# On-chip memory layout of the table-building phase: allocation order of staging, weight-input, metadata and transposed-input buffers that share space with the message-passing phase

A Trainium2 kernel in raw Bass, reviewed for correctness before it was run.

## The reference

~~~python
import numpy as np
import jax
import jax.numpy as jnp
def _softmax(x, axis=-1):
    return jax.nn.softmax(x, axis=axis)
def _gelu(x):
    return jax.nn.gelu(x, approximate=True)
def _silu(x):
    return jax.nn.silu(x)
def _sigmoid(x):
    return jax.nn.sigmoid(x)
def _layernorm(x, axis=-1, eps=1e-05):
    m = jnp.mean(x, axis=axis, keepdims=True)
    v = jnp.var(x, axis=axis, keepdims=True)
    return (x - m) / jnp.sqrt(v + eps)
def _scatter_add(tgt, idx, src, axis=0):
    return tgt.at[idx].add(src)
def _segment_sum(src, seg, n):
    return jax.ops.segment_sum(src, seg, n)
kernel_name = 'mk_gnn_resnorm_d2_gnn_r32_b62c65'
def setup_inputs(seed: int=0):
    np.random.seed(seed)
    _w = jnp.asarray
    def _rec_inputs():
        import jax
        import jax.numpy as jnp
        _gk = jax.random.key(seed)
        x = -0.0003713 + 1 * jax.random.normal(jax.random.fold_in(_gk, 1), (3125, 256), jnp.float32)
        src = jax.random.randint(jax.random.fold_in(_gk, 2), (50000,), 0, 3125, jnp.int32)
        dst = jax.random.randint(jax.random.fold_in(_gk, 3), (50000,), 0, 3125, jnp.int32)
        _o = jnp.argsort(dst, stable=True)
        src = src[_o]
        dst = dst[_o]
        edge_type_16 = jax.random.randint(jax.random.fold_in(_gk, 12), (50000,), 0, 16, jnp.int32)
        edge_type_5 = jax.random.randint(jax.random.fold_in(_gk, 13), (50000,), 0, 5, jnp.int32)
        edge_weight1 = jax.random.uniform(jax.random.fold_in(_gk, 14), (50000, 1), jnp.float32, 0.0, 1)
        node_type_3 = jax.random.randint(jax.random.fold_in(_gk, 15), (3125,), 0, 3, jnp.int32)
        return (x, src, dst, edge_type_16, edge_type_5, edge_weight1, node_type_3)
    x, src, dst, edge_type_16, edge_type_5, edge_weight1, node_type_3 = _rec_inputs()
    def _L0_gnn_setup():
        import jax, jax.numpy as jnp
        import numpy as np
        N_NTYPES, N_ETYPES, H, D = (3, 5, 8, 32)
        N, E, C = (50000, 9375, 256)
        def typed_linear(x, W, types, n_types):
            out = jnp.zeros((x.shape[0], W.shape[-1]), x.dtype)
            for t in range(n_types):
                out = out + jnp.where((types == t)[:, None], x @ W[t], 0.0)
            return out
        key = jax.random.key(seed)
        ks = jax.random.split(key, 13)
        s_c = 1.0 / np.sqrt(C)
        s_d = 1.0 / np.sqrt(D)
        return {'x': jax.random.normal(ks[0], (N, C), jnp.float32), 'Wk': jax.random.normal(ks[1], (N_NTYPES, C, C), jnp.float32) * s_c, 'Wq': jax.random.normal(ks[2], (N_NTYPES, C, C), jnp.float32) * s_c, 'Wv': jax.random.normal(ks[3], (N_NTYPES, C, C), jnp.float32) * s_c, 'Ratt': jax.random.normal(ks[4], (N_ETYPES, H, D, D), jnp.float32) * s_d, 'Rmsg': jax.random.normal(ks[5], (N_ETYPES, H, D, D), jnp.float32) * s_d, 'pri': jax.random.uniform(ks[6], (N_ETYPES, H), jnp.float32), 'Wa': jax.random.normal(ks[7], (N_NTYPES, C, C), jnp.float32) * s_c, 'skip': jax.random.normal(ks[8], (N_NTYPES,), jnp.float32), 'src': jax.random.randint(ks[9], (E,), 0, N), 'dst': jax.random.randint(ks[10], (E,), 0, N), 'etype': jax.random.randint(ks[11], (E,), 0, N_ETYPES), 'ntype': jax.random.randint(ks[12], (N,), 0, N_NTYPES)}
    _L0_gnn_all = _L0_gnn_setup()
    _L0_gnn_in = {k: v for k, v in _L0_gnn_all.items() if k in ('Wk', 'Wq', 'Wv', 'Ratt', 'Rmsg', 'pri', 'Wa', 'skip')}
    del _L0_gnn_all
    def _L1_gnn_setup():
        import jax, jax.numpy as jnp
        import numpy as np
        N_NODES = 50000
        N_EDGES = 25000
        NUM_RELS = 16
        FEAT = 256
        OUT = 256
        key = jax.random.key(seed)
        ks = jax.random.split(key, 7)
        h = jax.random.normal(ks[0], (N_NODES, FEAT), dtype=jnp.float32)
        norm = jax.random.uniform(ks[1], (N_EDGES, 1), dtype=jnp.float32)
        weight = jax.random.normal(ks[2], (NUM_RELS, FEAT, OUT), dtype=jnp.float32) * 0.05
        gate_weight = jax.random.normal(ks[3], (NUM_RELS, FEAT, 1), dtype=jnp.float32) * 0.05
        src = jax.random.randint(ks[4], (N_EDGES,), 0, N_NODES)
        dst = jax.random.randint(ks[5], (N_EDGES,), 0, N_NODES)
        rel_type = jax.random.randint(ks[6], (N_EDGES,), 0, NUM_RELS)
        return {'h': h, 'norm': norm, 'weight': weight, 'gate_weight': gate_weight, 'src': src, 'dst': dst, 'rel_type': rel_type}
    _L1_gnn_all = _L1_gnn_setup()
    _L1_gnn_in = {k: v for k, v in _L1_gnn_all.items() if k in ('weight', 'gate_weight')}
    del _L1_gnn_all
    return {'x': x, 'src': src, 'dst': dst, 'edge_type_16': edge_type_16, 'edge_type_5': edge_type_5, 'edge_weight1': edge_weight1, 'node_type_3': node_type_3, 'L0_gnn_Wk': _L0_gnn_in['Wk'], 'L0_gnn_Wq': _L0_gnn_in['Wq'], 'L0_gnn_Wv': _L0_gnn_in['Wv'], 'L0_gnn_Ratt': _L0_gnn_in['Ratt'], 'L0_gnn_Rmsg': _L0_gnn_in['Rmsg'], 'L0_gnn_pri': _L0_gnn_in['pri'], 'L0_gnn_Wa': _L0_gnn_in['Wa'], 'L0_gnn_skip': _L0_gnn_in['skip'], 'L1_gnn_weight': _L1_gnn_in['weight'], 'L1_gnn_gate_weight': _L1_gnn_in['gate_weight']}
def reference(x, src, dst, edge_type_16, edge_type_5, edge_weight1, node_type_3, L0_gnn_Wk, L0_gnn_Wq, L0_gnn_Wv, L0_gnn_Ratt, L0_gnn_Rmsg, L0_gnn_pri, L0_gnn_Wa, L0_gnn_skip, L1_gnn_weight, L1_gnn_gate_weight):
    import jax
    import jax.numpy as jnp
    def _L0_gnn_ref(x, Wk, Wq, Wv, Ratt, Rmsg, pri, Wa, skip, src, dst, etype, ntype):
        import jax, jax.numpy as jnp
        import numpy as np
        N_NTYPES, N_ETYPES, H, D = (3, 5, 8, 32)
        N, E, C = (50000, 9375, 256)
        def typed_linear(x, W, types, n_types):
            out = jnp.zeros((x.shape[0], W.shape[-1]), x.dtype)
            for t in range(n_types):
                out = out + jnp.where((types == t)[:, None], x @ W[t], 0.0)
            return out
        n = x.shape[0]
        k = typed_linear(x, Wk, ntype, N_NTYPES).reshape(n, H, D)
        q = typed_linear(x, Wq, ntype, N_NTYPES).reshape(n, H, D)
        v = typed_linear(x, Wv, ntype, N_NTYPES).reshape(n, H, D)
        k_e = k[src]
        v_e = v[src]
        q_e = q[dst]
        kw = jnp.zeros_like(k_e)
        mv = jnp.zeros_like(v_e)
        for r in range(N_ETYPES):
            m = (etype == r)[:, None, None]
            kw = kw + jnp.where(m, jnp.einsum('ehd,hdf->ehf', k_e, Ratt[r]), 0.0)
            mv = mv + jnp.where(m, jnp.einsum('ehd,hdf->ehf', v_e, Rmsg[r]), 0.0)
        a = (kw * q_e).sum(-1) * pri[etype] / jnp.sqrt(jnp.asarray(D, x.dtype))
        amax = jax.ops.segment_max(a, dst, num_segments=n)
        ex = jnp.exp(a - amax[dst])
        denom = jax.ops.segment_sum(ex, dst, num_segments=n)
        attn = ex / denom[dst]
        h = jax.ops.segment_sum(mv * attn[..., None], dst, num_segments=n)
        h = h.reshape(n, H * D)
        h = typed_linear(h, Wa, ntype, N_NTYPES)
        alpha = jax.nn.sigmoid(skip)[ntype][:, None]
        return h * alpha + x * (1.0 - alpha)
    def _L1_gnn_ref(h, norm, weight, gate_weight, src, dst, rel_type):
        import jax, jax.numpy as jnp
        import numpy as np
        N_NODES = 50000
        N_EDGES = 25000
        NUM_RELS = 16
        FEAT = 256
        OUT = 256
        n_nodes = h.shape[0]
        all_msg = jnp.einsum('nf,rfo->rno', h, weight)
        msg = all_msg[rel_type, src] * norm
        all_gate = jnp.einsum('nf,rf->rn', h, gate_weight[..., 0])
        gate = jax.nn.sigmoid(all_gate[rel_type, src])[:, None]
        msg = msg * gate
        agg = jax.ops.segment_sum(msg, dst, num_segments=n_nodes)
        return jax.nn.relu(agg)
    x = _layernorm(x + _L0_gnn_ref(x, L0_gnn_Wk, L0_gnn_Wq, L0_gnn_Wv, L0_gnn_Ratt, L0_gnn_Rmsg, L0_gnn_pri, L0_gnn_Wa, L0_gnn_skip, src, dst, edge_type_5, node_type_3), axis=-1)
    x = _layernorm(x + _L1_gnn_ref(x, edge_weight1, L1_gnn_weight, L1_gnn_gate_weight, src, dst, edge_type_16), axis=-1)
    return x
_drawn_inputs = setup_inputs
def setup_inputs(seed=0):
    import zlib
    import numpy as np
    out = dict(_drawn_inputs(seed))
    spreads = {}
    factors = {}
    for name, (base, spread) in spreads.items():
        noise = np.random.default_rng([zlib.crc32(name.encode()), seed]).standard_normal(out[name].shape)
        drawn = base * np.exp(spread * noise) if base else spread * noise
        out[name] = jnp.asarray(drawn.astype(out[name].dtype))
    for name, factor in factors.items():
        out[name] = (out[name] * factor).astype(out[name].dtype)
    return out
~~~

## The kernel before

This version failed with a data race:

~~~text
RaceCondition: Single-core race (core 0)
WRITE(wr_r) without proper synchronization with prior op READ(tstage) that updates t_stored0 to 240, but this WRITE only waited on t_stored0 >= 224. The prior op is SDMA packets on HWDGE queue of SP (qSPDynamicHW) engines 0,1,2,3,4,5,6,7,8,9,10 (#79 on engine 0).
Prior Instruction I-181 :  SP DMACopy wait:S[t_dve]>=147 out=[dt.float32@kv_table_set+7434240:[[2560, 121], [1, 2560]]] in=[dt.float32@tstage_set:[[5120, 121], [1, 2560]]] queue=qSPDynamicHW mode=Copy oob_is_err=True cce_op=AluOpType.bypass single_packet=False ant_dge_precooked=True  update:S[t_stored0]+=16
Current Instruction I-6701 : DVE TensorTensor wait:S[wr_high]>=1 out=[dt.float32r@wr_r_set+8192:[[16384, 128], [1, 4096]]] in=[dt.float32@kv_set+8320:[[16640, 128], [1, 4096]], dt.float32@wr_r_set:[[16384, 128], [1, 4096]]] op=AluOpType.subtract  update:S[wr_low]++1
~~~

Parts that the change does not touch are left out, as marked.

~~~python
from contextlib import ExitStack
import concourse.bass as bass
from concourse import mybir
F32 = mybir.dt.float32
F32R = mybir.dt.float32r
I32 = mybir.dt.int32
ALU = mybir.AluOpType
ACT = mybir.ActivationFunctionType
AX = mybir.AxisListType
P = 128
C = 256
HALVES = C // P
H, D = 8, 32
NT, ET, RT = 3, 5, 16
N, E = 3125, 50000
NODES = 121
ROUNDS = -(-N // NODES)
U = 16
G, GU = 4, 4
ROUND_EDGES = P * U
EPAD = E + ROUND_EDGES
COUNT_COLS = -(-E // P)
FAR = 1 << 20
BIG = 1e30
ROW = 2 * C + H
SUPER = 4
STEPS = -(-ROUNDS // SUPER)
TILES = STEPS * SUPER
NPAD = TILES * NODES
EPS = 1e-5
CHUNKS = RT // 2
QB = U // 2 // 2
MB = CHUNKS // 2
META = STEPS - 1
EARLY = 4
LAST = ROUNDS // 2 - 1
PARTS = 4
WINDOWS = -(-E // ROUND_EDGES)
EDGES = WINDOWS * ROUND_EDGES
FIELDS = 6
LB = 4
TABS = 6
QUADS = (ROUNDS - 2) // LB
def take(eng, sem, value):
    eng.wait_ge(sem, value)
    eng.sem_clear(sem)
class Round:
    def __init__(self, eng, i, par, again=False):
        self.eng, self.i, self.par = eng, i, par
        self.tile = 2 * i + (par - ROUNDS if again else par)
        self.number = 2 * i + par
        self.done = 2 * i + (par + 1)
        self.before = 2 * i + (par - 1)
        self.first = isinstance(i, int) and self.number == 0
        self.final = isinstance(i, int) and self.number == ROUNDS - 1
    @property
    def older(self):
        return None if isinstance(self.i, int) and self.i == 0 else Round(self.eng, self.i - 1, self.par)
    def nth(self, n, k):
        return self.i * (2 * n) + (self.par * n + k)
    def loads(self, n):
        return self.i * (16 * n) + 16 * n
    def stores_before(self):
        return self.i * 32 + 16 * self.par
    def stores(self):
        return self.i * 32 + 16 * (self.par + 1)
    def last(self):
        return Round(self.eng, self.i, 0) if self.par else Round(self.eng, self.i - 1, 1)
    def next(self):
        return Round(self.eng, self.i, 1) if self.par == 0 else Round(self.eng, self.i + 1, 0)
class Turn:
    def __init__(self, eng, i, q):
        self.eng, self.i, self.q, self.par = eng, i, q, q % 2
        self.number = i * LB + (q - 2)
        self.done = i * LB + (q - 1)
        self.again = i * LB + (q - 5)
        self.used = i * 128 + (128 if q >= 2 else 0)
    @property
    def refills(self):
        return not (isinstance(self.i, int) and self.number < LB)
    def loads(self, n):
        return self.i * (32 * n) + 16 * n * (self.q // 2)
    def stores_before(self):
        return self.i * (16 * LB) + 16 * (self.q - 2)
    def ahead(self):
        return Turn(self.eng, self.i, self.q + 2) if self.q < 2 else Turn(self.eng, self.i + 1, self.q - 2)
def turns(eng, body):
    for q in (2, 3):
        body(Turn(eng, 0, q))
    for q in range(LB):
        body(Turn(eng, 1, q))
    with eng.Fori(2, QUADS) as i:
        for q in range(LB):
            body(Turn(eng, i, q))
    for q in range(LB):
        body(Turn(eng, QUADS, q))
def settle(eng, sem):
    eng.wait_ge(sem, 1)
def wait(eng, sem, value):
    if not (isinstance(value, int) and value <= 0):
        eng.wait_ge(sem, value)
def build(nc, x, nt_rows, rec, dst_lines, norm, dst_grid, Wk, Wq, Wv, Ratt, Rmsg, pri, Wa, skip, Wr, gate_w, out):
    ktab = nc.dram_tensor("kv_table", [ROUNDS * NODES * ET, 2 * C], F32).ap()
    qtab = nc.dram_tensor("query_table", [ROUNDS * NODES, 2 * C], F32).ap()
    x1tab = nc.dram_tensor("x1_table", [ROUNDS * NODES, C], F32).ap()
    mtab = nc.dram_tensor("message_table", [ROUNDS * NODES * RT, C], F32).ap()
    ktab_n = ktab.rearrange("(n r) c -> n (r c)", r=ET)
    mtab_n = mtab.rearrange("(n r) c -> n (r c)", r=RT)
    scores_d, maxima_d, weights_d = (nc.dram_tensor(n, [H, EDGES], F32).ap()
                                     for n in ("scores_all", "maxima_all", "weights_all"))
    ctx = ExitStack()
    with ctx:
        def sb(name, shape, dt=F32, life=ctx):
            return life.enter_context(nc.sbuf_tensor(name, shape, dt))
        def sem(name):
            return ctx.enter_context(nc.semaphore(name))
        def sems(name, n):
            return [sem(f"{name}{k}") for k in range(n)]
        norms = sb("norms", [P, ROUNDS, U])
        dstl = sb("dstl", [P, ROUNDS, U])
        edge_mask = sb("edge_mask", [P, ROUNDS, 2, U])
        reach = sb("reach", [P, ROUNDS, 2, U])
        ends = sb("ends", [P, ROUNDS, 2])
        rows = sb("rows", [P, 2, ROUNDS, U], I32)
        starts = sb("starts", [1, ROUNDS], I32)
        fill = sb("fill", [1, ROUNDS])
        most = sb("most", [1, 1])
        overfull = sb("overfull", [1, 1], I32)
        ones = sb("ones", [P, 1])
        ident = sb("ident", [P, P])
        ident_r = sb("ident_r", [P, P], F32R)
        iota_n = sb("iota_n", [P, NODES])
        base = sb("base", [P, ROUNDS])
        nmask = sb("nmask", [P, TILES, NT])
        calpha = sb("calpha", [P, ROUNDS, NT])
        keep = sb("keep", [P, ROUNDS])
        alpha = sb("alpha", [P, NT])
        gw = sb("gw", [P, HALVES, RT])
        gw_r = sb("gw_r", [P, 2, HALVES, RT], F32R)
        eps = sb("eps", [P, 1])
        unused = sb("unused", [P, 1])
        idx = sb("idx", [P, 2, U], I32)
        st6 = sb("st6", [P, 6])
        mv = sb("mv", [P, 2])
        sd = sb("sd", [P, 1])
        rstd = sb("rstd", [P, 1])
        den = sb("den", [P, H])
        rden = sb("rden", [P, H])
        gsum = sb("gsum", [P, 2, H])
        eg = sb("eg", [P, RT])
        eg1 = sb("eg1", [P, RT])
        gate = sb("gate", [P, 2, RT])
        SN = SUPER * NODES
        with ExitStack() as t_life:
            def tsb(name, shape, dt=F32):
                return sb(name, shape, dt, t_life)
            w_r = tsb("w_r", [P, 2, 3, NT, HALVES, C], F32R)
            grid_i = tsb("grid_i", [P, COUNT_COLS], I32)
            x_all = tsb("x_all", [NODES, TILES + SUPER, C])
            rel_r = tsb("rel_r", [P, 2, 2, HALVES, ET, P], F32R)
            xm = tsb("xm", [NODES, NT, SUPER, C])
            kvT_r = tsb("kvT_r", [P, 2, 2, HALVES, SN], F32R)
            with ExitStack() as first_life:
                w_in = sb("w_in", [P, 3, NT, HALVES, C], F32, first_life)
                rel = sb("rel", [P, 2, HALVES, ET, P], F32, first_life)
            tstage = tsb("tstage", [NODES, 2, ET, 2 * C])
            qstage_r = tsb("qstage_r", [NODES, SUPER, 2, C], F32R)
            recs = tsb("recs", [P, ROUNDS, U, FIELDS], I32)
            cell = tsb("cell", [P, 2, ROUNDS, U])
            grid_f = tsb("grid_f", [P, COUNT_COLS])
            grid_o = tsb("grid_o", [P, COUNT_COLS])
            cnt = tsb("cnt", [P, ROUNDS])
            pris = tsb("pris", [P, HALVES, ET])
            nt_i = tsb("nt_i", [P, TILES], I32)
            skips = tsb("skips", [P, NT])
            xmT_r = tsb("xmT_r", [P, 2, NT, HALVES, SN], F32R)
            same = tsb("same", [P, ROUNDS, 2, U])
            line = tsb("line", [P, 2, ROUNDS * U])
        with ExitStack() as l_life:
            def lsb(name, shape, dt=F32):
                return sb(name, shape, dt, l_life)
            xb = lsb("xb", [NODES, 2, C])
            x1 = lsb("x1", [NODES, 2, C])
            z = lsb("z", [NODES, C])
            kv = lsb("kv", [P, 2, U, ROW])
            with ExitStack() as m_life:
                def msb(name, shape, dt=F32):
                    return sb(name, shape, dt, m_life)
                wr_r = msb("wr_r", [P, 2, HALVES, RT, C], F32R)
                mstage = msb("mstage", [NODES, 2, RT // PARTS, C])
                wa = msb("wa", [P, NT, HALVES, C])
                onehot_r = msb("onehot_r", [P, 2, U, NODES], F32R)
                onehotT_r = msb("onehotT_r", [NODES, U, P], F32R)
                qb_r = msb("qb_r", [NODES, 2, 2, C], F32R)
                S = msb("S", [P, H, U])
                masks = msb("masks", [P, 2, H, U])
                m2 = masks
                FB = msb("FB", [P, 2, H, U])
                carry_room = msb("carry_room", [P, 4 * P])
                ends_in = carry_room[:H, 0:2 * P].rearrange("p (k n) -> p k n", k=2)
                carry = msb("carry", [H, 2, P + 1])
                hN = z
                hm = msb("hm", [NODES, NT, C])
                hmT = msb("hmT", [P, HALVES, NT, NODES])
                x1T_r = msb("x1T_r", [P, 2, 2, HALVES, NODES], F32R)
            onehot_w = lsb("onehot_w", [P, LB, U, NODES])
            mrows = kv[:, :, :, :].rearrange("p b u c -> p (b u c)")[:, 0:LB * U * C].rearrange(
                "p (b u c) -> p b u c", b=LB, u=U)
        wr = kv[:, 1, :, :].rearrange("p u c -> p (u c)")[:, 0:HALVES * RT * C].rearrange(
            "p (h r c) -> p h r c", h=HALVES, r=RT)
        g_rec_w = FB[:, :, :, :].rearrange("p k h u -> p (k h u)").bitcast(I32)[:, 0:U * FIELDS].rearrange(
            "p (u f) -> p u f", f=FIELDS)
        g_e = masks[:, 0, :, :]
        g_norm = masks[:, 0, 0, :]
        g_local = S[:, 0, :]
        g_acc = carry_room[:NODES, 0:C + H]
        g_lines = kv[:, :, :, :].rearrange("p b u c -> p (b u c)")
        RW = ROUND_EDGES
        g_val, g_mask, g_run = (g_lines[:H, k * (RW + 1):(k + 1) * (RW + 1)] for k in range(3))
        g_here, g_beside, g_score = (g_lines[:H, 3 * (RW + 1) + k * RW:3 * (RW + 1) + (k + 1) * RW] for k in range(3))
        g_here, g_beside = g_here.bitcast(I32), g_beside.bitcast(I32)
        bank = [ctx.enter_context(nc.psum_tensor(f"bank{k}", [P, 512], F32)) for k in range(8)]
        b_x1T = bank[5][:, C:C + HALVES * NODES]
        b_ends = bank[2][:H, 0:2 * P]
        b_gate = bank[5][:NODES, 0:RT]
        b_l = (bank[0], bank[1], bank[2], bank[4])
        b_qe, b_ohT, b_agg, b_tmp, b_out, b_m = bank[0:2], bank[2], bank[3], bank[4], bank[5], bank[6:8]
        ld_grid, ld_x, ld_wa, ld_wr, ld_gw, ld_rel, ld_small, ld_rec = (sem(n) for n in (
            "ld_grid", "ld_x", "ld_wa", "ld_wr", "ld_gw", "ld_rel", "ld_small", "ld_rec"))
        ld_types = sem("ld_types")
        ld_x0, ld_w, w_high, w_low = sem("ld_x0"), sems("ld_w", 3), sem("w_high"), sem("w_low")
        rel_high, rel_low, wr_high, wr_low, gw_high, gw_low = (sem(n) for n in (
            "rel_high", "rel_low", "wr_high", "wr_low", "gw_high", "gw_low"))
        const_ready, zeroed, rel_ready, ident_high = (sem(n) for n in (
            "const_ready", "zeroed", "rel_ready", "ident_high"))
        pool_step = sem("pool_step")
        counted = sem("counted")
        alpha_exp, grid_ready, meta_step = sem("alpha_exp"), sem("grid_ready"), sem("meta_step")
        cnt_summed, starts_ready, tables_over, mask_ready = (sem(n) for n in (
            "cnt_summed", "starts_ready", "tables_over", "mask_ready"))
        xm_ready, x_filled, x_high, x_low, t_filled, t_act, t_dve = (sem(n) for n in (
            "xm_ready", "x_filled", "x_high", "x_low", "t_filled", "t_act", "t_dve"))
        t_stored, q_stored = sems("t_stored", 2), sems("q_stored", 2)
        q_loaded, x_loaded = sems("q_loaded", 2), sems("x_loaded", 2)
        idx_ready, oh_ready = sems("idx_ready", 2), sem("oh_ready")
        kv_landed = [sems(f"kv_landed{p}_", G) for p in range(2)]
        ohT_filled, ohT_ready = sems("ohT_filled", G), sems("ohT_ready", G)
        qe_ready, qe_used = sems("qe_ready", 2), sems("qe_used", 2)
        scored, carry_ends = sem("scored"), sem("carry_ends")
        masks_ready, scanned, carryT, ends_turned, ends_kept = (sem(n) for n in (
            "masks_ready", "scanned", "carryT", "ends_turned", "ends_kept"))
        carried, backT, maxima_step, d_ready, ex_ready = (sem(n) for n in (
            "carried", "backT", "maxima_step", "d_ready", "ex_ready"))
        weighted = sems("weighted", G)
        agg_done, table_in = sem("agg_done"), sem("table_in")
        den_ready, rden_ready, hN_ready, hm_ready = (sem(n) for n in (
            "den_ready", "rden_ready", "hN_ready", "hm_ready"))
        hT_filled, hT_ready = sems("hT_filled", HALVES), sems("hT_ready", HALVES)
        wa_done, xs_ready, z_ready, st_ready, mv_ready, sd_ready, rstd_ready, x1_ready = (sem(n) for n in (
            "wa_done", "xs_ready", "z_ready", "st_ready", "mv_ready", "sd_ready", "rstd_ready", "x1_ready"))
        x1T_filled, x1T_high, x1T_low, gate_psum, eg_ready, eg1_ready, gate_ready = (sem(n) for n in (
            "x1T_filled", "x1T_high", "x1T_low", "gate_psum", "eg_ready", "eg1_ready", "gate_ready"))
        m_filled, m_evac = sems("m_filled", 2), sems("m_evac", 2)
        m_stored = sems("m_stored", PARTS)
        x1_stored = sem("x1_stored")
        l_oh, l_agg = sem("l_oh"), sem("l_agg")
        l_landed = [sems(f"l_landed{q}_", 2) for q in range(LB)]
        l_x = sems("l_x", 2)
        l_z, l_st, l_mv, l_sd, l_rstd, l_y = (sem(n) for n in (
            "l_z", "l_st", "l_mv", "l_sd", "l_rstd", "l_y"))
        l_out = sem("l_out")
        fill_ready, overfull_ready = sem("fill_ready"), sem("overfull_ready")
        g_in, g_idx, g_rows, g_landed, g_scored, g_stored, g_out, g_less, g_exp, g_weighted, g_summed, g_next, g_link = (
            sem("g_" + n) for n in ("in", "idx", "rows", "landed", "scored", "stored", "out", "less", "exp",
                                    "weighted", "summed", "next", "link"))
        block = ctx.enter_context(nc.Block())
        PASSES = ((0, 0), (0, 1), (1, 0))
        class Plan:
            def __init__(self, tiles, last=False):
                self.width = tiles * NODES
                queries = [("q", t) for t in range(tiles)]
                tables = [[("tab", t, q) for q in range(TABS)] for t in range(tiles)]
                self.jobs = ([("kvT", k, h) for k in range(2) for h in range(HALVES)]
                             + (sum(tables, []) + queries if last else
                                tables[0] + queries[0:2] + tables[1] + queries[2:4] + tables[2] + tables[3]))
                act = [k for k in range(len(self.jobs)) if self.on_act(k)]
                dve = [k for k in range(len(self.jobs)) if self.on_dve(k)]
                self.nth_on_act = {k: n + 1 for n, k in enumerate(act)}
                self.nth_on_dve = {k: n + 1 for n, k in enumerate(dve)}
                self.turns = {} if last else {len(self.jobs) - 2 * NX + 2 * n: n for n in range(NX)}
            def on_act(self, k):
                kind = self.jobs[k]
                return kind[0] != "tab" or (kind[1] + kind[2]) % 2 == 0
            def on_dve(self, k):
                return self.jobs[k][0] != "tab" or not self.on_act(k)
            def last_of_tile(self, nth, t):
                return max(n for k, n in nth.items() if self.jobs[k][:2] == ("tab", t))
            def query(self, nth, t):
                return nth[self.jobs.index(("q", t))]
        TURNS = [(t, h) for t in range(NT) for h in range(HALVES)]
        NX = len(TURNS)
        LEFT = ROUNDS - (STEPS - 1) * SUPER
        full, final = Plan(SUPER), Plan(LEFT, last=True)
        NJ, NA, ND, JB = len(full.jobs), len(full.nth_on_act), len(full.nth_on_dve), 6
        def rounds(eng, body):
            for par in range(2):
                body(Round(eng, 0, par))
            with eng.Fori(1, LAST) as i:
                for par in range(2):
                    body(Round(eng, i, par))
            for par in range(2):
                body(Round(eng, LAST, par))
        def general(eng):
            eng.wait_ge(l_out, 16 * ROUNDS)
            eng.wait_ge(overfull_ready, 1)
            return eng.If(eng.value_load(overfull[0:1, 0:1], min_val=0, max_val=E) > 0)
        def tiles(eng, body):
            with eng.Fori(ROUNDS // 2, ROUNDS) as i:
                for par in range(2):
                    body(Round(eng, i, par, again=True))
        def table_part(eng, s, job, b):
            _, t, q = job
            st = tstage[:NODES, t % 2, :, :]
            eng.wait_ge(t_stored[t % 2], s * 32 + 16 * (t // 2))
            if q < 4:
                return st[:, 0:3, q * P:(q + 1) * P], b[:NODES, 0:3 * P].rearrange("p (r n) -> p r n", r=3)
            kk = q - 4
            return (st[:, 3:5, kk * C:(kk + 1) * C].rearrange("p r (h n) -> p h r n", h=HALVES),
                    b[:NODES, :].rearrange("p (h r n) -> p h r n", h=HALVES, r=2))
        @block.sync
        def _(sp):
            for k in range(2):
                sp.sem_inc(t_stored[k], 32)
                sp.sem_inc(q_stored[k], 32)
            sp.dma_start(nt_i[:NODES, :], nt_rows).then_inc(ld_types, 16)
            x_tiles = x.rearrange("(j p) c -> p j c", p=NODES)
            sp.dma_start(x_all[:, 0:SUPER, :], x_tiles[:, 0:SUPER, :]).then_inc(ld_x0, 16)
            for k, w in enumerate((Wk, Wv, Wq)):
                sp.dma_start(w_in[:, k, :, :, :], w.rearrange("t (h p) n -> p t h n", p=P)).then_inc(ld_w[k], 16)
            sp.dma_start(grid_i[:, :], dst_grid).then_inc(ld_grid, 16)
            sp.wait_ge(zeroed, 1)
            for k, r in enumerate((Ratt, Rmsg)):
                for h in range(H):
                    q = D * (h % 4)
                    sp.dma_start(rel[q:q + D, k, h // 4, :, q:q + D],
                                 r[:, h].rearrange("r d f -> d r f")).then_inc(ld_rel, 16)
            for h in range(H):
                q = D * (h % 4)
                sp.dma_start(pris[q:q + D, h // 4, :], pri[h:h + 1, :].to_broadcast([D, ET])).then_inc(ld_rel, 16)
            sp.dma_start(x_all[:, SUPER:TILES, :], x_tiles[:, SUPER:, :]).then_inc(ld_x, 16)
            def store_table(s, plan, t, to):
                sp.wait_ge(t_act, s * NA + plan.last_of_tile(plan.nth_on_act, t))
                sp.wait_ge(t_dve, s * ND + plan.last_of_tile(plan.nth_on_dve, t))
                sp.dma_start(to, tstage[:, t % 2, :, :].rearrange("p r c -> p (r c)")).then_inc(t_stored[t % 2], 16)
            def store_queries(s, plan, t, to):
                sp.wait_ge(t_act, s * NA + plan.query(plan.nth_on_act, t))
                sp.wait_ge(t_dve, s * ND + plan.query(plan.nth_on_dve, t))
                sp.dma_start(to, qstage_r[:, t, :, :].rearrange("p k c -> p (k c)").bitcast(F32)).then_inc(q_stored[t % 2], 16)
            def store_tables(s):
                def nodes(t):
                    return bass.ds(s * SN + (t - SUPER) * NODES, NODES)
                for t in range(SUPER):
                    store_table(s, full, t, ktab_n[nodes(t), :])
                    if t < 2:
                        for q in (2 * t, 2 * t + 1):
                            store_queries(s, full, q, qtab[nodes(q), :])
            with sp.Fori(1, STEPS) as s:
                store_tables(s)
            done = STEPS * SN - SN
            for t in range(LEFT):
                store_table(STEPS, final, t, ktab_n[done + t * NODES:done + (t + 1) * NODES, :])
# ... lines 372 to 415 left out
            with general(sp):
# ... lines 417 to 423 left out
                def load_neighbours(w, side):
                    for k, to in ((0, g_here), (side, g_beside)):
                        sp.dma_start(to, dst_lines[k:k + 1, window(w)].to_broadcast([H, ROUND_EDGES])
                                     ).then_inc(g_in, 16)
                with sp.Fori(0, WINDOWS) as w:
                    load_records(w)
                    take(sp, g_scored, 1)
                    sp.dma_start(scores_d[:, window(w)].rearrange("h (p u) -> p h u", p=P), S[:, :, :]).then_inc(g_stored, 16)
                    take(sp, g_stored, 16)
                with sp.Fori(0, WINDOWS) as w:
                    load_neighbours(w, 1)
                    sp.dma_start(g_val[:, 1:], scores_d[:, window(w)]).then_inc(g_in, 16)
                    take(sp, g_out, 1)
                    store_line(maxima_d, w, g_run[:, 1:])
                with sp.Fori(0, WINDOWS) as back:
                    w = back * -1 + (WINDOWS - 1)
                    load_neighbours(w, 2)
# ... lines 441 to 446 left out
                def tile0(f):
                    sp.dma_start(xb[:NODES, f.par, :], x[bass.ds(f.tile * NODES, NODES), :]).then_inc(x_loaded[f.par], 16)
                    with sp.Fori(0, WINDOWS) as w:
                        load_records(w)
                        sp.dma_start(g_e, weights_d[:, window(w)].rearrange("h (p u) -> p h u", p=P)).then_inc(g_in, 16)
# ... lines 452 to 456 left out
                def tile1(f):
                    sp.dma_start(xb[:NODES, f.par, :], x1tab[bass.ds(f.tile * NODES, NODES), :]).then_inc(l_x[f.par], 16)
                    with sp.Fori(0, WINDOWS) as w:
                        load_records(w)
                        sp.dma_start(g_norm, norm[window(w)].rearrange("(p u) -> p u", p=P)).then_inc(g_in, 16)
# ... lines 462 to 466 left out
        def _(pool):
            pool.memset(rel[:, :, :, :, :], 0.0).then_inc(zeroed, 1)
            pool.memset(ident[:, :], 0.0).then_inc(pool_step, 1)
            pool.memset(ones[:, :], 1.0)
# ... lines 471 to 479 left out
            pool.affine_select(out=ident[:, :], in_=ident[:, :], compare_op=ALU.not_equal, fill=1.0,
                               base=0, pattern=[[-1, P]], channel_multiplier=1).then_inc(const_ready, 1)
            pool.dma_start(skips[:, :], skip.rearrange("(a t) -> a t", a=1).to_broadcast([P, NT])).then_inc(ld_small, 16)
            pool.dma_start(gw[:, :, :], gate_w.rearrange("(h p) r -> p h r", p=P)).then_inc(ld_gw, 16)
            pool.wait_ge(starts_ready, 1)
            with pool.Fori(0, ROUNDS) as j:
                s = pool.value_load(starts[0:1, bass.ds(j, 1)], min_val=0, max_val=E)
                pool.dma_start(recs[:, bass.ds(j, 1), :, :].rearrange("p j u f -> p (j u f)"),
# ... lines 488 to 508 left out
            gather(1)
            with pool.Fori(2, ROUNDS // 2 + 1) as pair:
                gather(pair)
            for b in range(PARTS):
# ... lines 513 to 545 left out
        def _(pe):
# ... lines 547 to 549 left out
            def turn_x(s, n):
# ... lines 551 to 554 left out
                wait(pe, x_low, (s - 1) * NX + (n - 1))
                for q in range(SUPER):
                    last = nc.tensor.transpose(b[:, q * NODES:(q + 1) * NODES],
                                               xm[:, t, q, h * P:(h + 1) * P], ident[:NODES, :NODES])
# ... lines 559 to 564 left out
            def table_step(s, plan=full, first=False):
                pe.wait_ge(x_high, s * NX)
                pe.wait_ge(x_low, s * NX)
                for k, job in enumerate(plan.jobs):
# ... lines 569 to 576 left out
                    if job[0] == "kvT":
                        _, kk, ho = job
                        if first and ho == 0:
                            weights(kk)
                        terms = [(w_r[:, a, kk, t, h, ho * P:(ho + 1) * P], xmT_r[:, c, t, h, 0:plan.width])
                                 for t in range(NT) for h in range(HALVES) for a, c in PASSES]
                        for n, (lhsT, rhs) in enumerate(terms):
                            last = mm(b[:, 0:plan.width], lhsT, rhs, start=(n == 0), stop=(n == len(terms) - 1))
                    elif job[0] == "q":
                        o = slice(job[1] * NODES, (job[1] + 1) * NODES)
                        if first and job[1] == 0:
                            weights(2)
                        terms = [(xmT_r[:, a, t, h, o], w_r[:, c, 2, t, h, :])
                                 for t in range(NT) for h in range(HALVES) for a, c in PASSES]
                        for n, (lhsT, rhs) in enumerate(terms):
                            last = mm(b[:NODES, 0:C], lhsT, rhs, start=(n == 0), stop=(n == len(terms) - 1))
# ... lines 593 to 619 left out
            pe.wait_ge(starts_ready, 1)
            with pe.Fori(2, STEPS) as s:
                table_step(s)
            table_step(STEPS, final)
# ... lines 624 to 648 left out
            def turn_h(f, h):
                if h == 0:
                    pe.wait_ge(hm_ready, f.done)
                else:
                    pe.wait_ge(hT_ready[h - 1], f.done)
                for t in range(NT):
                    last = nc.tensor.transpose(b_tmp[:, t * NODES:(t + 1) * NODES],
                                               hm[:NODES, t, h * P:(h + 1) * P], ident[:NODES, :NODES])
                last.then_inc(hT_filled[h], 1)
            def project(f):
                for h in range(HALVES):
                    pe.wait_ge(hT_ready[h], f.done)
                for n, (h, t) in enumerate((h, t) for h in range(HALVES) for t in range(NT)):
                    last = mm(b_out[:NODES, 0:C], hmT[:, h, t, :], wa[:, t, h, :],
                              start=(n == 0), stop=(n == 2 * NT - 1))
                last.then_inc(wa_done, 1)
            def turn_x1(f):
# ... lines 666 to 812 left out
        def _(act):
# ... lines 814 to 819 left out
            def keep_xT(s, n):
                t, h = TURNS[n]
                act.wait_ge(x_filled, (s - 1) * NX + (n + 1))
                a(xmT_r[:, 0, t, h, :], bank[6 + n % 2][:, 0:SN], ACT.Copy).then_inc(x_high, 1)
            def keep_weights(k):
                act.wait_ge(ld_w[k], 16)
                a(w_r[:, 0, k, :, :, :], w_in[:, k, :, :, :], ACT.Copy).then_inc(w_high, 1)
            keep_weights(0)
            for n in range(NX):
# ... lines 829 to 837 left out
            act.wait_ge(rel_ready, HALVES)
            a(rel_r[:, 0, :, :, :, :], rel[:, :, :, :, :], ACT.Copy).then_inc(rel_high, 1)
            act.wait_ge(w_low, 3)
            act.wait_ge(rel_low, 1)
# ... lines 842 to 844 left out
            def table_step(s, plan=full):
                for k, job in enumerate(plan.jobs):
# ... lines 847 to 856 left out
                    elif job[0] == "q":
                        t = job[1]
                        act.wait_ge(q_stored[t % 2], s * 32)
                        o, i = qstage_r[:, t, 0, :], b[:NODES, 0:C]
                    else:
                        o, i = table_part(act, s, job, b)
                    a(o, i, ACT.Copy).then_inc(t_act, 1)
            with act.Fori(1, STEPS) as s:
                table_step(s)
            table_step(STEPS, final)
# ... lines 867 to 879 left out
            def keep_hT(f, h):
                act.wait_ge(hT_filled[h], f.done)
                a(hmT[:, h, :, :], b_tmp[:, 0:NT * NODES].rearrange("p (t n) -> p t n", t=NT),
                  ACT.Copy).then_inc(hT_ready[h], 1)
            def residual(f):
# ... lines 885 to 1001 left out
        def _(dve):
# ... lines 1003 to 1014 left out
            dve.wait_ge(ld_types, 16)
            for t in range(NT):
                link(v.tensor_scalar(nmask[:NODES, 0:TILES, t], nt_i[:NODES, :], float(t), None, ALU.is_equal))
            def mix():
                dve.wait_ge(alpha_exp, 1)
                link(v.tensor_scalar_add(alpha[:, :], alpha[:, :], 1.0))
                link(v.reciprocal(alpha[:, :], alpha[:, :]))
                for t in range(NT):
                    link(v.tensor_scalar(calpha[:NODES, :, t], nmask[:NODES, 0:ROUNDS, t], alpha[:NODES, t:t + 1], None, ALU.mult))
                link(v.tensor_reduce(keep[:NODES, :], calpha[:NODES, :, :], AX.X, ALU.add))
# ... lines 1025 to 1027 left out
            def make_xm(s):
                for t in range(NT):
                    for q in range(SUPER):
                        j = bass.ds(s * SUPER + (q - SUPER), 1)
                        last = v.tensor_scalar(xm[:, t, q, :], x_all[:, j, :].rearrange("p j c -> p (j c)"),
                                               nmask[:NODES, j, t], None, ALU.mult)
                last.then_inc(xm_ready, 1)
            def keep_xT_low(s, n):
                t, h = TURNS[n]
                dve.wait_ge(x_high, (s - 1) * NX + (n + 1))
                low_part(xmT_r[:, 1, t, h, :], bank[6 + n % 2][:, 0:SN], xmT_r[:, 0, t, h, :]).then_inc(x_low, 1)
            dve.wait_ge(ld_x0, 16)
            dve.wait_ge(const_ready, 1)
            make_xm(1)
            def weights_low(k):
                dve.wait_ge(w_high, k + 1)
                low_part(w_r[:, 1, k, :, :, :], w_in[:, k, :, :, :], w_r[:, 0, k, :, :, :]).then_inc(w_low, 1)
            weights_low(0)
            for n in range(NX):
# ... lines 1047 to 1050 left out
            for h in range(HALVES):
                v.scalar_tensor_tensor(rel[:, 0, h, :, :], rel[:, 0, h, :, :], float(D) ** -0.5,
                                       pris[:, h, :].unsqueeze(2).broadcast_to([P, ET, P]),
                                       ALU.mult, ALU.mult).then_inc(rel_ready, 1)
            dve.wait_ge(gw_high, 1)
            low_part(gw_r[:, 1, :, :], gw[:, :, :], gw_r[:, 0, :, :]).then_inc(gw_low, 1)
            dve.wait_ge(rel_high, 1)
            low_part(rel_r[:, 1, :, :, :, :], rel[:, :, :, :, :], rel_r[:, 0, :, :, :, :]).then_inc(rel_low, 1)
            mix()
            dve.wait_ge(ld_grid, 16)
# ... lines 1061 to 1064 left out
            def table_step(s, plan=full, left=()):
# ... lines 1066 to 1069 left out
                for k, job in enumerate(plan.jobs):
# ... lines 1071 to 1085 left out
                    else:
                        parts, i = [qstage_r[:, job[1], part, :] for part in range(2)], b[:NODES, 0:C]
                    low_part(parts[1], i, parts[0]).then_inc(t_dve, 1)
            table_step(1, left=range(EARLY, ROUNDS))
# ... lines 1090 to 1097 left out
            v.tensor_scalar(overfull[:, :], most[:, :], -float(ROUND_EDGES), 0.0, ALU.add, ALU.max).then_inc(overfull_ready, 1)
            with dve.Fori(2, META) as s:
                table_step(s)
            dve.wait_ge(ld_rec, 32 * ROUNDS)
# ... lines 1102 to 1119 left out
            link(v.tensor_copy(ends[:, :, 1], reach[:, :, 1, 0]))
            for k, types in enumerate((ET, RT)):
                link(v.scalar_tensor_tensor(rows[:, k, :, :], field(0), float(types), field(1 + k), ALU.mult, ALU.add))
            with dve.Fori(META, STEPS) as s:
                table_step(s)
            table_step(STEPS, final)
# ... lines 1126 to 1153 left out
            def normalise(f, sums=b_agg):
# ... lines 1155 to 1164 left out
                wait(dve, hT_filled[HALVES - 1], f.number)
                for t in range(NT):
                    last = v.tensor_scalar(hm[:NODES, t, :], hN[:NODES, :], calpha[:NODES, bass.ds(f.tile, 1), t],
                                           None, ALU.mult)
# ... lines 1169 to 1297 left out
            with general(dve):
# ... lines 1299 to 1302 left out
                with dve.Fori(0, WINDOWS):
                    take(dve, g_in, 16)
                    v.scalar_tensor_tensor(idx[:, 0, :], f(0), float(ET), f(1), ALU.mult, ALU.add)
                    v.tensor_scalar(idx[:, 1, :], f(3), float(N - 1), None, ALU.min).then_inc(g_idx, 1)
                    take(dve, g_landed, 1)
# ... lines 1308 to 1347 left out
                def tile0(r):
                    step_on(v.memset(g_acc, 0.0))
                    with dve.Fori(0, WINDOWS):
                        begin(r.tile, onehot_r, 1, ET)
                        take(dve, g_landed, 1)
                        step_on(v.tensor_copy(kv[:, 0, :, 2 * C:ROW], g_e.rearrange("p h u -> p u h")))
# ... lines 1354 to 1380 left out
def kernel(**inputs):
    import numpy as np
    import concourse.bacc as bacc
    from concourse.bass_utils import run_bass_kernel_spmd
    given = {k: np.asarray(v) for k, v in inputs.items()}
# ... lines 1386 to 1412 left out
    for name, a in arrays.items():
        sent[f"in_{name}"] = np.ascontiguousarray(a)
        args[name] = nc.dram_tensor(f"in_{name}", a.shape, mybir.dt.from_np(a.dtype), kind="ExternalInput").ap()
    out = nc.dram_tensor("out", (ROUNDS * NODES, C), F32, kind="ExternalOutput").ap()
# ... lines 1417 to 1420 left out
~~~

## The change

The table phase and the message phase share one SBUF range, because the buffers of `t_life` are released before those of `l_life` are allocated. The change puts the metadata buffers (`recs` to `line`) directly after `kvT_r`. `w_in` and `rel`, with `tstage` and `qstage_r` reusing their space, follow, and `xmT_r` goes last. The low half of `wr_r` then lies over metadata that DVE has already consumed instead of over `tstage`, whose last stores may still be running.

~~~diff
--- before.py
+++ after.py
@@ -159,24 +159,24 @@
             x_all = tsb("x_all", [NODES, TILES + SUPER, C])
             rel_r = tsb("rel_r", [P, 2, 2, HALVES, ET, P], F32R)
             xm = tsb("xm", [NODES, NT, SUPER, C])
             kvT_r = tsb("kvT_r", [P, 2, 2, HALVES, SN], F32R)
-            with ExitStack() as first_life:
-                w_in = sb("w_in", [P, 3, NT, HALVES, C], F32, first_life)
-                rel = sb("rel", [P, 2, HALVES, ET, P], F32, first_life)
-            tstage = tsb("tstage", [NODES, 2, ET, 2 * C])
-            qstage_r = tsb("qstage_r", [NODES, SUPER, 2, C], F32R)
             recs = tsb("recs", [P, ROUNDS, U, FIELDS], I32)
             cell = tsb("cell", [P, 2, ROUNDS, U])
             grid_f = tsb("grid_f", [P, COUNT_COLS])
             grid_o = tsb("grid_o", [P, COUNT_COLS])
             cnt = tsb("cnt", [P, ROUNDS])
             pris = tsb("pris", [P, HALVES, ET])
             nt_i = tsb("nt_i", [P, TILES], I32)
             skips = tsb("skips", [P, NT])
-            xmT_r = tsb("xmT_r", [P, 2, NT, HALVES, SN], F32R)
             same = tsb("same", [P, ROUNDS, 2, U])
             line = tsb("line", [P, 2, ROUNDS * U])
+            with ExitStack() as first_life:
+                w_in = sb("w_in", [P, 3, NT, HALVES, C], F32, first_life)
+                rel = sb("rel", [P, 2, HALVES, ET, P], F32, first_life)
+            tstage = tsb("tstage", [NODES, 2, ET, 2 * C])
+            qstage_r = tsb("qstage_r", [NODES, SUPER, 2, C], F32R)
+            xmT_r = tsb("xmT_r", [P, 2, NT, HALVES, SN], F32R)
         with ExitStack() as l_life:
             def lsb(name, shape, dt=F32):
                 return sb(name, shape, dt, l_life)
             xb = lsb("xb", [NODES, 2, C])
~~~

## The check

The check is the build for the chip, then a run in the instruction-level simulator with its race detector on. The run must end, and the outputs must be finite and agree with the reference within bounds. The ways it can end:

A. it passes
B. a data race: two accesses to the same memory (SBUF, PSUM or DRAM) that nothing orders, a PSUM bank conflict among them
C. a semaphore race: a wait that different increments can meet, or an increment or clear that is not ordered with a wait and can change what the wait sees
D. deadlock or hang: instructions wait on each other for ever, whether the build finds the cycle, the simulator stops, or the run times out
E. NaN or inf turns up in an output or on the way
F. wrong values: finite, but they differ from the reference by more than the check allows
G. a read of memory that was never written or still holds another tile's data, or an access out of bounds
H. the build refuses the kernel: no space, an operand or instruction that the hardware rules do not allow, or a check of the builder such as low-precision accumulation
I. the chip stops the program with an error

## The review, before the run

Only addresses change. All offsets below are bytes per partition from the common start of `t_life` and `l_life`, computed without padding.

**New map, table phase.**
- `w_r` 0, `grid_i` 36864, `x_all` 38428, `rel_r` 71196, `xm` 91676, `kvT_r` 103964 to 119452: unchanged.
- `recs` 119452, `cell` 129436, the small buffers up to 136160, `same` to 139488, `line` to 142816.
- `w_in` and `rel` 142816 to 171488; over them `tstage` 142816 to 163296 and `qstage_r` 163296 to 171488.
- `xmT_r` 171488 to 194720.

**Map, message phase (unchanged).**
- `kv` 5120 to 71680, `wr_r` to 137216 (low half from 104448), `mstage` to 145408, `wa` to 151552.
- `onehot_r` to 167040, `onehotT_r` to 175232, `qb_r` to 179328, the rest to 194816.

**Checked and found safe.**
- Space: the `t_life` total is the same, and `l_life` still sets the peak. With about 17 KB of persistent buffers it stays just under 208 KiB.
- `w_in`/`rel` against `tstage`/`qstage_r`: both pairs are 28672 bytes at one base, so their overlap is as before. ACT still waits `act.wait_ge(w_low, 3)` and `act.wait_ge(rel_low, 1)` before the first table step.
- The reported race: `wr_r` low now covers the `kvT_r` tail, `recs` through `skips`, and 1056 bytes of `same`. DVE itself waits `dve.wait_ge(ld_rec, 32 * ROUNDS)` and consumes the records. The final query jobs put DVE behind PE's last `kvT_r` read.
- `xmT_r`: the tail of `onehotT_r`, `qb_r`, `S` and later buffers lie over it. PE's last read precedes the final `t_filled`, which ACT consumes, and DVE waits for ACT's `t_act`.
- `mstage[1]` starts at 141312 and reaches `tstage[0]`. It is written only after gathered rows have passed through a whole round, and the gather must itself have waited for the stores.

**Doubtful: what now lies over `tstage` and `qstage_r`.** The final step has LEFT = 2 tiles. Each `t_stored` starts at 32 and gains 32 in each of six full steps, giving 224. The last store takes it to 240. The final `table_part` waits only for `s * 32 + 16 * (t // 2)` = 224. The reported error confirms that, at `wr_low`, DVE's history held no more than 224 for `t_stored0`.

1. `onehot_r[0]` is 151552 to 159296 and `onehot_r[1]` is 159296 to 167040. They cover the end of `tstage[0]`, all of `tstage[1]`, `qstage_r` tile 0 and most of tile 1. Round 0's one-hot needs only `dstl` and `iota_n`, not a gather or a loaded query. In the old layout `onehot_r` lay over `recs`, the small buffers and the head of `xmT_r`, so no store wait was needed. None is added. Without a hidden wait for 240 on both `t_stored` semaphores, this write races with the last two table stores.
2. `wa`, 145408 to 151552, lies inside `tstage[0]` (142816 to 153056). Before, it covered `qstage_r` tiles 2 and 3 plus `recs`. The final query jobs' wait `act.wait_ge(q_stored[t % 2], s * 32)` already covered those query stores transitively. Now its load needs the last store of `tstage[0]` to have finished, which a wait for `t_stored[0]` at 240 would show. Program order on SP is no substitute: the Trainium skill's "DMA: Bandwidth & Descriptors" says only the full completion count shows a DMA has finished, and queue order does not.
3. Counted without padding, `onehotT_r` starts at 167040 and takes the last 352 bytes of `qstage_r` tile 1, which the final step stores. The transposes of round 0 need only the one-hot, so they also need `q_stored[1]` at 240.

These three could be closed by waits in the omitted DVE, SP and ACT lines. The pool engine must wait for the table stores before it gathers, but that knowledge reaches DVE only with the first `kv_landed`, later than the first one-hot.

**Least trust:** the first DVE write of `onehot_r` against the final SP store of `tstage`.

Numerics and shapes are unchanged. The earlier run stopped before the message phase finished, so later faults there are unproven.

A 27%, B 61%, C 3%, D 2%, E 1%, F 3%, G 1%, H 1%, I 1%

Forecast: B

## The result

The version failed with a data race.

~~~text
RaceCondition: Single-core race (core 0)
WRITE(onehotT_r) without proper synchronization with prior op READ(qstage_r) that updates q_stored1 to 240, but this WRITE only waited on q_stored1 >= 224. The prior op is SDMA packets on HWDGE queue of SP (qSPDynamicHW) engines 0,1,2,3,4,5,6,7,8,9,10 (#82 on engine 0).
Prior Instruction I-190 :  SP DMACopy wait:S[t_dve]>=152 out=[dt.float32@query_table_set+1548800:[[512, 121], [1, 512]]] in=[dt.float32@qstage_r_set+512:[[2048, 121], [1, 512]]] queue=qSPDynamicHW mode=Copy oob_is_err=True cce_op=AluOpType.bypass single_packet=False ant_dge_precooked=True  update:S[q_stored1]+=16
Current Instruction I-5435 : ACT Activation wait:S[ohT_filled0]>=1 out=[dt.float32r@onehotT_r_set:[[2048, 121], [1, 512]]] in=[dt.float32@bank2_set:[[512, 121], [1, 512]], 0, 1, 0] func=ActivationFunctionType.Copy  update:S[ohT_ready0]++1
~~~

## The repair

A later version passed the same check. Against the failing version:

~~~diff
--- before.py
+++ after.py
@@ -167,20 +167,20 @@
             cnt = tsb("cnt", [P, ROUNDS])
             pris = tsb("pris", [P, HALVES, ET])
             nt_i = tsb("nt_i", [P, TILES], I32)
             skips = tsb("skips", [P, NT])
             same = tsb("same", [P, ROUNDS, 2, U])
             line = tsb("line", [P, 2, ROUNDS * U])
             with ExitStack() as first_life:
                 w_in = sb("w_in", [P, 3, NT, HALVES, C], F32, first_life)
                 rel = sb("rel", [P, 2, HALVES, ET, P], F32, first_life)
+            qstage_r = tsb("qstage_r", [NODES, SUPER, 2, C], F32R)
             tstage = tsb("tstage", [NODES, 2, ET, 2 * C])
-            qstage_r = tsb("qstage_r", [NODES, SUPER, 2, C], F32R)
             xmT_r = tsb("xmT_r", [P, 2, NT, HALVES, SN], F32R)
         with ExitStack() as l_life:
             def lsb(name, shape, dt=F32):
                 return sb(name, shape, dt, l_life)
             xb = lsb("xb", [NODES, 2, C])
             x1 = lsb("x1", [NODES, 2, C])
             z = lsb("z", [NODES, C])
             kv = lsb("kv", [P, 2, U, ROW])
             with ExitStack() as m_life:
~~~

## Why

**The fault is an overlap that the new order creates.** The offsets below are bytes per partition from the common start of `t_life` and `l_life`. They are computed from the declared shapes without padding.

- `w_in` starts at 142816. `tstage` takes 142816 to 163296 and `qstage_r` takes 163296 to 171488.
- One tile of `qstage_r` is 2048 bytes, so tile 1 lies at 165344 to 167392.
- `onehotT_r` in the message phase lies at 167040 to 175232. Its first 352 bytes are the last 88 floats of tile 1.
- Before the change `onehotT_r` lay wholly inside `xmT_r`, which no printed DMA reads.

**The semaphore arithmetic gives the tool's numbers.** ROUNDS is 26, STEPS is 7 and LEFT is 2.

- `sp.sem_inc(q_stored[k], 32)` starts each count at 32. `sp.Fori(1, STEPS)` has six trips with two stores per semaphore, which adds 192 and gives 224.
- The final step stores one more tile per semaphore, which gives 240.
- The prior op reads `qstage_r_set+512`, which is tile 1, since a tile is 512 elements. It writes at 1548800, which is 3025 × 512, and 3025 is 25 × 121. It is the last tile's query store.
- Its wait `S[t_dve]>=152` is 7 × 20 + 12, the last DVE job of the final plan.

ACT's final query job waits `act.wait_ge(q_stored[t % 2], s * 32)`, which is 224. That covers the earlier stores from the staging buffer, but not the store that follows this job.

The reported ACT instruction waits on `ohT_filled0` and copies `bank2` into the first 512 columns of `onehotT_r`. Nothing in that chain had waited for `q_stored1` to reach 240. The write may therefore land while the SDMA engines still read tile 1.

**The repair** declares `qstage_r` before `tstage`. `qstage_r` then lies at 142816 to 151008 and `tstage` at 151008 to 171488. `onehotT_r` now covers the end of `tstage[1]` and the head of `xmT_r`, and no byte of `qstage_r`. The moved `qstage_r` line is the whole repair and no wait is added. It cures this race, because the two accesses no longer share bytes.

The repaired layout has overlaps of its own:

- `onehotT_r` and `onehot_r` lie over `tstage`.
- `wa` lies over the last 1504 bytes of `qstage_r` tile 1, tiles 2 and 3, and the first 544 bytes of `tstage[0]`.
- `mstage[1]` lies over tile 0 and the first 544 bytes of tile 1.

The passing run shows these are ordered in that version. An order from the table stores to the first one-hot would also cover `onehotT_r`, since the one-hot feeds the transposes behind `ohT_filled`. The line that gives this order is not printed.

**Not undone by the repair** is the placement of `recs` through `line` ahead of `w_in`. That placement moved `qstage_r` up by 23364 bytes, onto the start of `onehotT_r`. It also keeps the low half of `wr_r` off `tstage`, which answers the earlier race. The repair keeps it, and the repaired version passes.

Another possible cure for this pair would leave the order alone and make ACT wait for `q_stored[1]` at 240 before its first `onehotT_r` copy (not run).

**Not settled:** which line orders the one-hot writes behind the table stores, and whether the failing layout held further races after the point where the tool stopped.

## On a chip

It could do harm on a chip: ACT could replace the last low-half query values of the last node tile with one-hot entries before the store has read them, so finite but wrong queries would reach DRAM without an error. This rests on the code and on the Trainium skill's "DMA: Bandwidth & Descriptors", which says that only the full completion count shows a DMA has finished. Nothing shown measures how often the timing would go wrong.

## The review in hindsight

The forecast was right, and item 3 named the failing pair exactly: it says that `onehotT_r` "takes the last 352 bytes of `qstage_r` tile 1", and it asked for "`q_stored[1]` at 240". The deciding step was to lay both phases on one byte map and set the final waits of 224 against the last stores' 240.

The ranking was off. The review gave least trust to "the first DVE write of `onehot_r` against the final SP store of `tstage`". It also stated that knowledge of the table stores "reaches DVE only with the first `kv_landed`, later than the first one-hot". That ordering was asserted, not read from a printed line.

The failing run reached the ACT copy of the transposed one-hot, which depends on an earlier one-hot write, without reporting `onehot_r`. The repaired version still puts `onehot_r` over `tstage` and passes. So that pair is ordered there, and the query store was the weak one.

A hint was in the printed code. The final plan runs `sum(tables, []) + queries if last`, so the query stores depend on the last jobs of the phase. Knowing that the table stores are done says nothing about them.

## What to carry to other kernels

When buffers of two phases share space, a reorder of declarations can change which pairs alias, even though no instruction changes. Redraw the byte map for both phases. For each new overlap, find the wait that covers the last DMA out of the old buffer. A wait inside the producing loop may cover only earlier stores; here it stopped at 224 while the last store ended at 240. Check each staging buffer against its own semaphores, since order behind one buffer's stores does not by itself cover another's later stores.
